# A change to a kernel

A Trainium2 kernel in raw Bass. Each change is traced through the code before it is run; then its result is given, and at the end why.

## The inputs

From the reference program:

~~~python
kernel_name = 'mk_flamingo_gated_d4_seqx_r4_63bc36'
~~~

The reference program's inputs, by name, type and shape:

~~~text
x: float32 [4, 1024, 256]
ctx_1024: float32 [4, 77, 256]
mask_BxSxS2_ik1: int32 [4, 1024, 77]
g_xattn: float32 [4]
g_ffn: float32 [4]
L0_xattn_Wq: float32 [256, 256]
L0_xattn_bq: float32 [256]
L0_xattn_Wk: float32 [256, 256]
L0_xattn_bk: float32 [256]
L0_xattn_Wv: float32 [256, 256]
L0_xattn_bv: float32 [256]
L0_xattn_Wo: float32 [256, 256]
L0_xattn_bo: float32 [256]
L0_ffn_prototypes: float32 [32, 256]
L0_ffn_B: float32 [32, 16, 256]
L0_ffn_A: float32 [32, 256, 16]
L0_ffn_bias: float32 [32, 256]
L0_ffn_temp: float32 []
L1_xattn_w_kv: float32 [256, 2048]
L1_xattn_w_q: float32 [256, 1024]
L1_xattn_w_out1: float32 [1024, 256]
L1_xattn_w_out2: float32 [256, 256]
L1_xattn_gamma: float32 [256]
L1_ffn_w_gate: float32 [1024, 256]
L1_ffn_w_up: float32 [1024, 256]
L1_ffn_w_down: float32 [256, 1024]
L2_xattn_Wk1: float32 [16, 256, 16]
L2_xattn_Wv1: float32 [16, 256, 16]
L2_xattn_Wq1: float32 [16, 256, 16]
L2_xattn_Wo1: float32 [256, 256]
L2_xattn_bo1: float32 [256]
L2_xattn_Wk2: float32 [16, 256, 16]
L2_xattn_Wv2: float32 [16, 256, 16]
L2_xattn_Wq2: float32 [16, 256, 16]
L2_xattn_Wo2: float32 [256, 256]
L2_xattn_bo2: float32 [256]
L2_xattn_Wf: float32 [256, 256]
L2_xattn_bf: float32 [256]
L2_xattn_g1: float32 [256]
L2_xattn_b1: float32 [256]
L2_xattn_g2: float32 [256]
L2_xattn_b2: float32 [256]
L2_xattn_g3: float32 [256]
L2_xattn_b3: float32 [256]
L2_ffn_router_indices: int32 [512, 2]
L2_ffn_routing_weights: float32 [512, 8]
L2_ffn_gate_up_proj: float32 [8, 256, 512]
L2_ffn_gate_up_proj_bias: float32 [8, 512]
L2_ffn_down_proj: float32 [8, 256, 256]
L2_ffn_down_proj_bias: float32 [8, 256]
L3_xattn_Wq: float32 [256, 256]
L3_xattn_bq: float32 [256]
L3_xattn_Wk: float32 [256, 256]
L3_xattn_bk: float32 [256]
L3_xattn_Wv: float32 [256, 256]
L3_xattn_bv: float32 [256]
L3_ffn_gate_kernel: float32 [256, 8]
L3_ffn_w0_kernel: float32 [8, 256, 512]
L3_ffn_w1_kernel: float32 [8, 256, 512]
L3_ffn_wo_kernel: float32 [8, 512, 256]
~~~

## The kernel

This version passes the check below. Parts that the changes do not touch are left out, as marked.

~~~python
from contextlib import ExitStack
import concourse.bass as bass
from concourse import mybir
import numpy as np
P = 128
D = 256
KD = D // P
B, S = 4, 1024
T = B * S // P
TB = S // P
CH = 4
CT = CH * P
NC = 77
H = 16
HH = 8
HK = HH * NC
BK = HK // 2
KCH = -(-HK // P)
KLAST = HK - (KCH - 1) * P
UN = 2 * CH
PBUF = 4
# ... lines 22 to 28 left out
VEC = ["L0_xattn_bo", "L1_xattn_gamma", "L2_xattn_bo1", "L2_xattn_bo2", "L2_xattn_bf",
       "L2_xattn_g1", "L2_xattn_b1", "L2_xattn_g2", "L2_xattn_b2", "L2_xattn_g3", "L2_xattn_b3", "L3_xattn_bv"]
WEIGHTS = {"L0": ["L0_Wq", "L0_Wk", "L0_Wv", "L0_Wo"],
# ... lines 32 to 39 left out
COL = ["L0_xattn_bq", "L0_xattn_bk", "L0_xattn_bv", "L3_xattn_bq", "L3_xattn_bk"]
class Count:
    def __init__(self, sem, start=0):
        self.sem, self.base, self.k = sem, start, 0
# ... lines 44 to 48 left out
class Chip:
    def __init__(self, nc, ctx):
        self.nc, self.ctx = nc, ctx
    def keep(self, name, shape, dt=F32):
        return self.ctx.enter_context(self.nc.sbuf_tensor(name, shape, dt))
# ... lines 54 to 62 left out
    def load(self, sp, names, dram):
        for name in names:
            sp.dma_start(self.w[name], dram[name]).then_inc(self.w_in[name], 16)
    def settle(self, eng):
        eng.sem_inc(self.settled[str(eng.engine)], 1)
    def col(self, name):
        n = COL.index(name)
        return self.cols[:, 2 * n:2 * n + 2]
    def vec(self, name):
        n = VEC.index(name)
# ... lines 73 to 79 stand in the diff
    with ExitStack() as ctx:
        raw_gates = ctx.enter_context(nc.sbuf_tensor("raw_gates", [P, 2 * B], F32))
        gates_in = ctx.enter_context(nc.semaphore("gates_in"))
        zeroed = ctx.enter_context(nc.semaphore("zeroed"))
# ... lines 84 to 104 stand in the diff
            nc.gpsimd.memset(chip.neghalf[:], -0.5)
            nc.gpsimd.memset(chip.half[:], 0.5)
            nc.gpsimd.memset(chip.ones[:], 1.0)
            pool.wait_ge(zeroed, 1)
            nc.gpsimd.affine_select(out=chip.ident[:], in_=chip.ident[:], compare_op=ALU.not_equal, fill=1.0,
# ... lines 110 to 138 left out
def context_stage(chip, dram, kind):
# ... lines 140 to 146 left out
    with ExitStack() as ctx:
        def sb(name, shape, dt=F32):
            return ctx.enter_context(nc.sbuf_tensor(f"{kind}_{name}", shape, dt))
        def sem(name):
            return ctx.enter_context(nc.semaphore(f"{kind}_{name}"))
        S_ps = [ctx.enter_context(nc.psum_tensor(f"{kind}_scores{i}", [P, 2, 512], F32)) for i in range(2)]
        T_ps = ctx.enter_context(nc.psum_tensor(f"{kind}_turned", [P, 1024], F32))
        R_ps = [ctx.enter_context(nc.psum_tensor(f"{kind}_ring{i}", [P, 512], F32)) for i in range(2)]
        ctx_rep = sb("ctx_rep", [P, KD, HK])
        xn = sb("xn", [P, CH, D])
        xT = sb("xT", [P, 2 if fold else 1, KD, CT])
        prob = sb("prob", [P, PBUF, HK])
        probT = sb("probT", [P, 2, 2, KCH, CT])
# ... lines 160 to 193 left out
        rep_done, rep_free = sem("rep_done"), sem("rep_free")
        blocks_done = sem("blocks_done")
        pairs_done = sem("pairs_done")
        stats_done, rstd_done, xn_done, xn_free = sem("stats_done"), sem("rstd_done"), sem("xn_done"), sem("xn_free")
        ring_full, ring_free = sem("ring_full"), sem("ring_free")
        s_full = sem("s_full")
        shifted, exp_done, inv_done, p_done = sem("shifted"), sem("exp_done"), sem("inv_done"), sem("p_done")
        t_full, t_free = sem("t_full"), sem("t_free")
# ... lines 202 to 210 left out
        def rows(c):
            return P if c < KCH - 1 else KLAST
        at = {}
# ... lines 214 to 230 left out
        def _(pe):
            ring = Count(ring_full)
            stepfree = Count(ring_free)
            def bank():
                pe.wait_ge(ring_free, stepfree.up())
                return R_ps[(stepfree.k - 1) % 2]
# ... lines 237 to 385 left out
        def _(act):
# ... lines 387 to 389 left out
            def filled():
                act.wait_ge(ring_full, full.up())
                return R_ps[(full.k - 1) % 2]
# ... lines 393 to 474 left out
        def _(dve):
# ... lines 476 to 484 left out
            first = step.k
            PER = {"L0": 51, "L1": 36, "L2": 32}[kind]
# ... lines 487 to 596 left out
        def _(pool):
# ... lines 598 to 608 left out
            first = step.k
            PER = {"L0": 6, "L1": 6, "L2": 0}[kind]
            BEFORE = 0 if kind == "L2" else 1
            def batch(b, more):
# ... lines 613 to 633 left out
                def out(j, piece):
# ... lines 635 to 642 left out
                    if kind == "L0":
                        pool.wait_ge(ring_free, AHEAD + b * RINGS + 2 + at["res", j, more])
# ... lines 645 to 664 left out
        if kind == "L2":
            @block.sync
            def _(sp):
                sp.sem_inc(x_done, 1)
                def load(g):
                    sp.wait_ge(xn_free, g + 1)
                    chip.settle(sp)
                    sp.dma_start(xn[:], dram["a"][:, bass.ds(g * CH, CH), :]).then_inc(xn_done, 16)
                def batch(b, more):
# ... lines 674 to 676 left out
                    for j in range(2):
                        sp.wait_ge(ring_free, AHEAD + b * RINGS + 2 + at["res", j, more])
# ... lines 679 to 687 left out
def attend_stage(chip, dram, kind):
# ... lines 689 to 692 left out
    masked = normed = kind == "L0"
    G, UNITS = T // CH, 2 * T
    BIG = -1e30
    with ExitStack() as ctx:
        def sb(name, shape, dt=F32):
            return ctx.enter_context(nc.sbuf_tensor(f"{kind}_{name}", shape, dt))
        def sem(name):
            return ctx.enter_context(nc.semaphore(f"{kind}_{name}"))
        S_ps = [ctx.enter_context(nc.psum_tensor(f"{kind}_scores{i}", [P, 2, 512], F32)) for i in range(2)]
        T_ps = ctx.enter_context(nc.psum_tensor(f"{kind}_turned", [P, 1024], F32))
        R_ps = [ctx.enter_context(nc.psum_tensor(f"{kind}_ring{i}", [P, 512], F32)) for i in range(2)]
# ... lines 704 to 712 stand in the diff
            stat, mv, rs, ve = sb("stat", [P, 2, CH, 6]), sb("mv", [P, 2, CH, 2]), sb("rs", [P, 2, CH]), sb("ve", [P, 2, CH])
            nm, nb = sb("nm", [P, 2, CH]), sb("nb", [P, 2, CH])
            gvec = sb("gvec", [P, D])
# ... lines 716 to 722 stand in the diff
        s_full, shifted, exp_done, inv_done, p_done = sem("s_full"), sem("shifted"), sem("exp_done"), sem("inv_done"), sem("p_done")
        t_full, t_free = sem("t_full"), sem("t_free")
# ... lines 725 to 739 stand in the diff
                if b:
                    sp.wait_ge(masks_done, b)
# ... lines 742 to 764 stand in the diff
                sp.wait_ge(stored, 16 * G)
        @block.tensor
        def _(pe):
            if masked:
                pe.wait_ge(chip.loaded, N_LOADED)
            for name in WEIGHTS[kind]:
# ... lines 771 to 814 stand in the diff
                            pe.wait_ge(masks_done, b + 1)
                pe.wait_ge(shifted, U + 1)
                if masked:
                    for a in range(2):
                        nc.tensor.matmul(S_ps[U % 2][:, a, 0:BK], identb[:], wide(maskb[:, b % 2, g % 2 * CH + i, :].unsqueeze(1), [P, 4, NC]),
                                         start=True, stop=False)
                for a in range(2):
                    mm = nc.tensor.matmul(S_ps[U % 2][:, a, 0:BK], qT[64 * a:64 * a + 64, g % 2, hf, i * P:(i + 1) * P],
                                          kblk[64 * a:64 * a + 64, b % 2, hf, :, :].rearrange("p h k -> p (h k)"), start=not masked, stop=True)
                mm.then_inc(s_full, 1)
# ... lines 825 to 858 stand in the diff
            for s in range(UNITS + UN):
# ... lines 860 to 862 left out
                if g + 1 < G:
# ... lines 864 to 867 left out
                if g >= 1:
# ... lines 869 to 872 left out
                    if u == 6:
                        combine(g - 1, 1)
# ... lines 875 to 901 stand in the diff
                    nc.scalar.activation(qT[:, g % 2, m, :], o[:], ACT.Copy).then_inc(ring_free, 1)
            def exp(U):
                act.wait_ge(shifted, U + 3)
                nc.scalar.activation(prob[:, U % PBUF, :], prob[:, U % PBUF, :], ACT.Exp, scale=scale).then_inc(exp_done, 1)
            def turn(U):
                g, u = divmod(U, UN)
                i, hf = u // 2, u % 2
                act.wait_ge(t_full, U + 1)
# ... lines 910 to 922 stand in the diff
                    nc.scalar.activation(res[:, i, :], o[:, 0:D], ACT.Identity, scale=gate).then_inc(ring_free, 1)
                else:
                    if g and i == 0:
                        act.wait_ge(stored, 16 * g)
                    nc.scalar.activation(res[:, i, :], o[:, 0:D], ACT.Copy).then_inc(ring_free, 1)
            def normalise(g, i):
                j = g % 2
# ... lines 930 to 936 stand in the diff
            for i in range(CH if normed else 0):
                normalise(0, i)
            turn_x(0)
            for i in range(CH if normed else 0):
# ... lines 941 to 943 left out
            for s in range(UNITS + UN):
# ... lines 945 to 952 left out
                if g >= 1:
# ... lines 954 to 957 left out
                    if u == 6:
                        combine(g - 1, 1)
                        combine(g - 1, 2)
                    if u == 7:
                        combine(g - 1, 3)
                if normed and g + 2 < G and 3 <= u <= 6:
                    normalise(g + 2, u - 3)
                if 0 <= s - LAG < UNITS:
                    turn(s - LAG)
        @block.vector
        def _(dve):
# ... lines 969 to 972 left out
            def stats(g, half):
# ... lines 974 to 976 left out
                if half:
                    link(ins)
                    chip.settle(dve)
                    for i in range(CH):
# ... lines 981 to 996 stand in the diff
                ins.then_inc(blocks_done, 1)
# ... lines 998 to 1000 left out
            def unit(U):
                dve.wait_ge(s_full, U + 1)
                s = S_ps[U % 2][:, :, 0:BK].rearrange("p a (h k) -> p a h k", k=NC)
                m = mx[:, U % 2, :].rearrange("p (a h) -> p a h", a=2)
                link(nc.vector.tensor_reduce(m, s, AX.X, ALU.max))
                if U >= PBUF:
                    dve.wait_ge(t_full, U - PBUF + 1)
                nc.vector.tensor_tensor(prob[:, U % PBUF, :].rearrange("p (a h k) -> p a h k", a=2, k=NC), s,
                                        wide(m.unsqueeze(3), [P, 2, 4, NC]), ALU.subtract).then_inc(shifted, 1)
            def total(U):
                dve.wait_ge(exp_done, U + 1)
                link(nc.vector.tensor_reduce(sm[:, U % 4, :], prob[:, U % PBUF, :].rearrange("p (h k) -> p h k", k=NC), AX.X, ALU.add))
                nc.vector.reciprocal(rc[:, U % 4, :], sm[:, U % 4, :]).then_inc(inv_done, 1)
            if masked:
                dve.wait_ge(chip.loaded, N_LOADED)
            for g in range(2 if normed else 0):
# ... lines 1017 to 1025 stand in the diff
                g, u = divmod(s, UN)
                if s < UNITS:
# ... lines 1028 to 1030 left out
                if normed and g + 2 < G:
                    if g == 0 and u == 0:
# ... lines 1033 to 1038 stand in the diff
                    elif masked:
                        masks(g // 2 + 1)
        @block.gpsimd
        def _(pool):
# ... lines 1043 to 1046 left out
            def rstd(g):
                j = g % 2
                pool.wait_ge(stats_done, g + 1)
                chip.settle(pool)
                link(nc.gpsimd.tensor_scalar(ve[:, j, :], mv[:, j, :, 1], 1e-5, None, ALU.add))
                link(nc.gpsimd.tensor_scalar(nm[:, j, :], mv[:, j, :, 0], -1.0, None, ALU.mult))
                link(nc.gpsimd.tensor_tensor(rs[:, j, :], ve[:, j, :], chip.neghalf[:, 0:CH], ALU.pow))
                nc.gpsimd.tensor_tensor(nb[:, j, :], nm[:, j, :], rs[:, j, :], ALU.mult).then_inc(rstd_done, 1)
            def divide(U):
                pool.wait_ge(inv_done, U + 1)
                nc.gpsimd.tensor_tensor(prob[:, U % PBUF, :].rearrange("p (h k) -> p h k", k=NC),
                                        prob[:, U % PBUF, :].rearrange("p (h k) -> p h k", k=NC),
# ... lines 1059 to 1075 stand in the diff
            replicate()
            if normed:
                link(nc.gpsimd.tensor_scalar(gvec[:], chip.vec("L0_xattn_bo"), 1.0, gate, ALU.mult, ALU.mult))
                rstd(0)
                rstd(1)
            for s in range(UNITS + UN + 4):
                g, u = divmod(s, UN)
                if 0 <= s - 2 < UNITS:
                    divide(s - 2)
                if normed and g + 2 < G and u == 2:
                    rstd(g + 2)
                if normed:
                    if 1 <= g <= G and u == 7:
                        update(g - 1, 0)
                    if g >= 2 and u < 3:
                        update(g - 2, u + 1)
def pipelined(eng, phases, n=T, unroll=2, ring=2, order=None):
    order = order or range(len(phases))
    depth = len(phases) - 1
    lead = depth + ring + (-depth - ring) % unroll
    def step(s, static):
        for k in order:
# ... lines 1098 to 1113 left out
class Links:
    def __init__(self, eng, sem, per, n=T, start=0, order=None):
        self.eng, self.sem, self.per, self.n, self.start = eng, sem, per, n, start
        self.order = list(order or range(len(per)))
# ... lines 1118 to 1122 left out
    def __call__(self, ins):
        self.k += 1
        ins.then_inc(self.sem, 1)
        self.eng.wait_ge(self.sem, self.value + self.k)
# ... lines 1127 to 1130 left out
def experts_stage(chip, dram):
    nc, w = chip.nc, chip.w
    NE, R = 32, 512
    RK = R // P
    gate = chip.gates[:, B:B + 1]
    with ExitStack() as ctx:
        def sb(name, shape, dt=F32):
            return ctx.enter_context(nc.sbuf_tensor(f"L0F_{name}", shape, dt))
        def sem(name):
            return ctx.enter_context(nc.semaphore(f"L0F_{name}"))
# ... lines 1141 to 1146 left out
        xn, xT = sb("xn", [P, 2, D]), sb("xT", [P, 2, KD, P])
# ... lines 1148 to 1153 left out
        G, Gb = sb("G", [P, 2, NE]), sb("Gb", [P, 2, NE])
# ... lines 1155 to 1157 left out
        s = {n: sem(n) for n in names}
        block = ctx.enter_context(nc.Block())
# ... lines 1160 to 1165 stand in the diff
                pe.wait_ge(chip.w_in[name], 16)
            pe.wait_ge(s["pre"], 1)
# ... lines 1168 to 1186 left out
            def turn_h(t, p):
# ... lines 1188 to 1193 left out
                nc.tensor.transpose(gT_ps[:, 0:P], G[:, p, :], chip.ident[:]).then_inc(s["gT_full"], 1)
# ... lines 1195 to 1204 left out
        def _(act):
            for n in ("xT_free", "d_free", "hT_free", "gT_free", "o_free"):
                act.sem_inc(s[n], 1)
            def copy_x(t, p):
# ... lines 1209 to 1212 left out
                nc.scalar.activation(xT[:, p, :, :].rearrange("p k t -> p (k t)"), xT_ps[:, 0:D], ACT.Copy).then_inc(s["xT_free"], 1)
            def distance(t, p):
                act.wait_ge(s["d_full"], t + 1)
                act.wait_ge(s["G_done"], t + 1)
                nc.scalar.activation(dist[:, p, :], d_ps[:, 0:NE], ACT.Copy, scale=2.0).then_inc(s["d_free"], 1)
# ... lines 1218 to 1220 left out
            def copy_h(t, p):
                act.wait_ge(s["hT_full"], t + 1)
                nc.scalar.activation(hT[:, p, :, :].rearrange("p k t -> p (k t)"), hT_ps[:], ACT.Copy).then_inc(s["hT_free"], 1)
                act.wait_ge(s["gT_full"], t + 1)
                nc.scalar.activation(gT[:, p, :], gT_ps[:, 0:P], ACT.Copy).then_inc(s["gT_free"], 1)
# ... lines 1226 to 1319 left out
def ternary_stage(chip, dram):
# ... lines 1321 to 1325 left out
    with ExitStack() as ctx:
        def sb(name, shape, dt=F32):
            return ctx.enter_context(nc.sbuf_tensor(f"L1F_{name}", shape, dt))
        def sem(name):
            return ctx.enter_context(nc.semaphore(f"L1F_{name}"))
# ... lines 1331 to 1340 left out
        xn, xq, xqb, xT = sb("xn", [P, 2, D]), sb("xq", [P, 2, D]), sb("xqb", [P, 2, D], BF16), sb("xT", [P, 2, KD, P], BF16)
# ... lines 1342 to 1350 left out
        order = ("gate", "up", "down")
# ... lines 1352 to 1535 left out
def routed_stage(chip, dram):
    nc = chip.nc
    E, F, SEQ = 8, 256, 512
    NT = SEQ // P
    N = NT * E
    gate = chip.gates[:, B + 2:B + 3]
    with ExitStack() as ctx:
        def sb(name, shape, dt=F32):
            return ctx.enter_context(nc.sbuf_tensor(f"L2F_{name}", shape, dt))
# ... lines 1545 to 1553 left out
        xn, xT = sb("xn", [P, NT, D]), sb("xT", [P, NT, KD, P])
# ... lines 1555 to 1562 left out
        def _(sp):
# ... lines 1564 to 1566 left out
            for e in range(E):
                cols = slice(e * 2 * F, (e + 1) * 2 * F)
# ... lines 1569 to 1694 left out
def single_stage(chip, dram):
    nc, w = chip.nc, chip.w
    NCP = 80
    gate = chip.gates[:, 3:4]
    with ExitStack() as ctx:
        def sb(name, shape, dt=F32):
            return ctx.enter_context(nc.sbuf_tensor(f"L3_{name}", shape, dt))
# ... lines 1702 to 1707 left out
        xn, xT = sb("xn", [P, 2, D]), sb("xT", [P, 2, KD, P])
# ... lines 1709 to 1714 left out
        NU = 8
# ... lines 1716 to 1760 left out
            def values(t, q):
                pe.wait_ge(s["pT_free"], t + 2)
                pe.wait_ge(s["o_free"], t + 4)
                nc.tensor.matmul(o_ps[:, 0:D], pT[:, q % 2, :], v[:].rearrange("k b d -> k (b d)")[:, bass.ds((t - q) * (D // NU), D)],
                                 start=True, stop=True).then_inc(s["o_full"], 1)
# ... lines 1766 to 1854 left out
def self_stage(chip, dram):
# ... lines 1856 to 1861 left out
    QUADS = H // 4
    VC = HD + 1
    STEPS = [(0, kt) for kt in range(TB // 2)] + [(1, kt) for kt in range(TB)]
    NS = len(STEPS)
    PEAKS = [(i, hs) for i in range(TB) for hs in (((0, 1), (2, 3)) if i < TB // 2 else ((0,), (1,), (2,), (3,)))]
    NP = len(PEAKS)
    SHARE = ((0, 0, 0, 2, 7, 5, 4, 3, 3, 0, 0, 0), (3, 2, 1, 2, 4, 4, 3, 3, 2, 0, 0, 0))
    TURN_AT = 9
    with ExitStack() as ctx:
        def sb(name, shape, dt=F32):
            return ctx.enter_context(nc.sbuf_tensor(f"L2S_{name}", shape, dt))
# ... lines 1873 to 1880 left out
        xT = sb("xT", [P, KD, S])
# ... lines 1882 to 1967 left out
            def load(b, q, which, cols, sem):
                t = {"q": q6, "k": k6}[which]
                chip.settle(sp)
                src = dram["parts"][bass.ds(b * 2 + (0 if which == "q" else 1), 1)]
                for slot, n, p in ((0, 3, 0), (3, 2, 0 if which == "q" else 1), (5, 1, 0 if which == "q" else 2)):
                    sp.dma_start(t[slot * HD:(slot + n) * HD, q % 2, :, cols],
                                 src[:, q, p:p + n, :, :, cols].rearrange("o p d h s -> (o p d) h s")).then_inc(sem, 16)
# ... lines 1975 to 2124 left out
                def values(q, st):
                    c, kt = STEPS[st]
                    step = (QUADS * b + q) * NS + st
                    last = 3 if c == 0 else TB - 1
                    pe.wait_ge(s["exp_done"], 4 * step + 4 + 2)
                    if kt == 0:
                        pe.wait_ge(s["o_copied"], 2 * (QUADS * b + q) + c + 1)
                    lo = low(st)
                    for j in range(4):
                        h = 4 * q + j
                        mm = nc.tensor.matmul(o_ps[32 * j:32 * j + 32, lo:512], v[:, kt, h * VC:h * VC + 32], pT[:, st % 2, j, lo:512],
                                              start=(kt == 0), stop=(kt == last))
                    mm.then_inc(s["pv_done"], 1)
# ... lines 2138 to 2225 left out
        def _(dve):
# ... lines 2227 to 2235 left out
            PER = 2 + QUADS + 2 * QUADS + 5
# ... lines 2237 to 2321 left out
        def _(pool):
# ... lines 2323 to 2332 left out
            PER = 6
# ... lines 2334 to 2372 left out
def mixture_stage(chip, dram):
    nc = chip.nc
    E, F = 8, 512
    FK = F // P
    BLOCKS = T * P * 2 // P + E - 1
    REGION = T * P + P
    NJ = BLOCKS + 1
    RING = 8
    gate = chip.gates[:, B + 3:B + 4]
    with ExitStack() as outer:
        def keep(name, shape, dt=F32):
            return outer.enter_context(nc.sbuf_tensor(f"L3F_{name}", shape, dt))
# ... lines 2385 to 2389 left out
        route_tokens(chip, dram, dict(E=E, F=F, NJ=NJ, REGION=REGION, BLOCKS=BLOCKS, RING=RING, w0=w0, w1=w1, wo=wo, where=where,
                                      share=share, table=table, weights_in=weights_in))
        clear_semaphores(nc)
        expert_blocks(chip, dram, dict(E=E, F=F, FK=FK, NJ=NJ, REGION=REGION, BLOCKS=BLOCKS, w0=w0, w1=w1, wo=wo, table=table,
                                       weights_in=weights_in))
        clear_semaphores(nc)
        combine_results(chip, dram, where, share, gate)
def route_tokens(chip, dram, a):
    nc = chip.nc
    E, F, NJ, REGION, RING = a["E"], a["F"], a["NJ"], a["REGION"], a["RING"]
    where, share, table, weights_in = a["where"], a["share"], a["table"], a["weights_in"]
    with ExitStack() as ctx:
        def sb(name, shape, dt=F32):
            return ctx.enter_context(nc.sbuf_tensor(f"L3R_{name}", shape, dt))
# ... lines 2404 to 2408 left out
        wg, before = sb("wg", [P, KD, E]), sb("before", [P, P])
        regions, steps, jota, seen = sb("regions", [P, E]), sb("steps", [P, T]), sb("jota", [1, NJ]), sb("seen", [P, 2, E])
        stat, mv, ve, rs = sb("stat", [P, 2, 6]), sb("mv", [P, 2, 2]), sb("ve", [P, 2]), sb("rs", [P, 2])
        xn, xT = sb("xn", [P, RING, D]), sb("xT", [P, 2, KD, P])
# ... lines 2413 to 2417 left out
        rows, experts, closer, hots = sb("rows", [P, 2 * T]), sb("experts", [P, 2 * T]), sb("closer", [P, E]), sb("hots", [P, 2 * T, E])
# ... lines 2419 to 2426 left out
        def _(sp):
# ... lines 2428 to 2437 left out
            for e in range(E):
                end = sp.value_load(table[0:1, 2 * NJ + e:2 * NJ + e + 1], min_val=e * REGION, max_val=e * REGION + T * P)
# ... lines 2440 to 2597 left out
def expert_blocks(chip, dram, a):
    nc = chip.nc
    E, F, FK, NJ, REGION, BLOCKS = a["E"], a["F"], a["FK"], a["NJ"], a["REGION"], a["BLOCKS"]
    w0, w1, wo, table = a["w0"], a["w1"], a["wo"], a["table"]
    with ExitStack() as ctx:
        def sb(name, shape, dt=F32):
            return ctx.enter_context(nc.sbuf_tensor(f"L3B_{name}", shape, dt))
# ... lines 2605 to 2609 left out
        xb, xT, y = sb("xb", [P, 2, D]), sb("xT", [P, 2, KD, P]), sb("y", [P, 2, D])
# ... lines 2611 to 2618 left out
        def _(sp):
            def load(j, q):
                if not (isinstance(j, int) and j < 2):
                    sp.wait_ge(s["xT_full"], j - 1)
                    chip.settle(sp)
                row = sp.value_load(table[0:1, bass.ds(j + NJ, 1)], min_val=0, max_val=E * REGION + (E - 1) * P)
                sp.dma_start(xb[:, q, :], dram["rows"][bass.ds(row, P), :]).then_inc(s[f"loaded{q}"], 16)
# ... lines 2626 to 2699 left out
def combine_results(chip, dram, where, share, gate):
    nc = chip.nc
    RING = 4
    with ExitStack() as ctx:
        got = ctx.enter_context(nc.sbuf_tensor("L3C_got", [P, RING, 2, D], F32))
        at = ctx.enter_context(nc.sbuf_tensor("L3C_at", [P, RING, 2], U32))
# ... lines 2706 to 2731 left out
def post_stage(chip, dram):
    nc, w = chip.nc, chip.w
    RING = 4
    gate = chip.gates[:, 2:3]
    with ExitStack() as ctx:
        def sb(name, shape, dt=F32):
            return ctx.enter_context(nc.sbuf_tensor(f"L2P_{name}", shape, dt))
# ... lines 2739 to 2752 left out
        def _(sp):
            def load(t, q):
                if later(t):
                    sp.wait_ge(s["c_done"], t - RING + 1)
                    chip.settle(sp)
                sp.dma_start(r[:, q, :], dram["b"][:, bass.ds(t, 1), :].rearrange("p t d -> p (t d)")).then_inc(s[f"loaded{q}"], 16)
# ... lines 2759 to 2787 left out
        def _(dve):
# ... lines 2789 to 2791 left out
            def bias(t, q):
                dve.wait_ge(s[f"loaded{q}"], (t - q) * (16 // RING) + 16)
                nc.vector.tensor_tensor(r[:, q, :], r[:, q, :], chip.vec("L2_xattn_bo2"), ALU.add).then_inc(s["biased"], 1)
# ... lines 2795 to 2811 left out
            def add(t, q):
                link.enter(6, t)
                dve.wait_ge(s["f_full"], t + 1)
                nc.vector.tensor_tensor(f[:, q, :], f_ps[q % 2][:, 0:D], chip.vec("L2_xattn_bf"), ALU.add).then_inc(s["f_taken"], 1)
# ... lines 2816 to 2832 left out
        def _(pool):
            nc.gpsimd.tensor_scalar(gain[:], chip.vec("L2_xattn_g3"), 1.0, gate, ALU.mult, ALU.mult).then_inc(s["pool_step"], 1)
            nc.gpsimd.tensor_scalar(shift[:], chip.vec("L2_xattn_b3"), 1.0, gate, ALU.mult, ALU.mult).then_inc(s["pool_step"], 1)
# ... lines 2836 to 2851 left out
def clear_semaphores(nc):
# ... lines 2853 to 2860 stand in the diff
        chip = Chip(nc, ctx)
        chip.x = chip.keep("x_sb", [P, T * D])
        chip.ident = chip.keep("ident", [P, P])
        chip.ones = chip.keep("ones", [P, P])
        chip.neghalf = chip.keep("neghalf", [P, 32])
        chip.half = chip.keep("half", [P, 32])
        chip.iota = chip.keep("iota", [P, 32])
        chip.gates = chip.keep("gates", [P, 2 * B])
# ... lines 2869 to 2875 stand in the diff
        chip.w, chip.w_in = {}, {}
        chip.zone(WEIGHTS["L1"], dram, 0)
        chip.zone(WEIGHTS["L2S"] + WEIGHTS["L2"], dram, 0)
        chip.zone(WEIGHTS["L0"] + WEIGHTS["L0F"], dram, ZONE_B)
        chip.zone(WEIGHTS["L1F"], dram, ZONE_B)
        chip.zone(WEIGHTS["L3"], dram, ZONE_B)
        for name in chip.w:
            chip.w_in[name] = ctx.enter_context(nc.semaphore("in_" + name))
        chip.queued = {n: ctx.enter_context(nc.semaphore(n)) for n in ["mrow_in"] + [f"scattered{q}" for q in range(8)] + [f"gathered{q}" for q in range(4)]}
        chip.settled = {str(e.engine): ctx.enter_context(nc.semaphore(f"settled{i}")) for i, e in enumerate((nc.vector, nc.gpsimd, nc.scalar, nc.sync, nc.tensor))}
        dram = dict(dram)
# ... lines 2887 to 2889 left out
        dram["rows"] = nc.dram_tensor("expert_rows", (8 * (T + 1) * P + 8 * P, D), F32, kind="Internal").ap()
# ... lines 2891 to 2917 left out
def lay_out(a):
    tiles = lambda m: m.reshape(T, P, m.shape[-1]).transpose(1, 0, 2)
    ins = {"x": tiles(a["x"]), "mask": tiles(a["mask_BxSxS2_ik1"]), "g_xattn": a["g_xattn"], "g_ffn": a["g_ffn"],
           "ctxT": rows_first(a["ctx_1024"].reshape(B * NC, D).T)}
    p = np.arange(P)
# ... lines 2923 to 2931 stand in the diff
        ins[n] = a[n].reshape(KD, P).T
    ins["L0_Wq"] = rows_first(a["L0_xattn_Wq"].T)
    ins["L0_Wk"] = rows_first(a["L0_xattn_Wk"].T)
    ins["L0_Wv"] = rows_first(a["L0_xattn_Wv"].T)
    ins["L0_Wo"] = rows_first(a["L0_xattn_Wo"].T)
# ... lines 2937 to 2980 left out
    dram = {k: nc.dram_tensor("in_" + k, v.shape, mybir.dt.from_np(v.dtype), kind="ExternalInput").ap()
            for k, v in arrays.items()}
# ... lines 2983 to 2986 left out
~~~

## The check

Each version is built for the chip and then run in the instruction-level simulator with its race detector on. The run must end, and the outputs must be finite and agree with the reference within bounds. A version can fail by a data race, a semaphore race, a deadlock, NaN or inf, wrong values, a read of memory that it has not written, or a refusal by the build. The simulator fills memory that was never written with NaN and refuses most reads of bytes that still belong to an earlier tile.

## Change 1, to the kernel above

~~~diff
--- before.py
+++ after.py
@@ -73,7 +73,7 @@
         return self.vecs[:, n * D:(n + 1) * D]
 def wide(ap, shape):
     return ap.to_broadcast(shape)
-N_LOADED = 16 * (2 + 1 + len(COL) + 1)
+N_LOADED = 16 * (2 + 2 + len(COL) + 1)
 N_FOLLOWED = 16 * (len(VEC) - 1 + B - 1)
 def load_stage(chip, dram):
     nc = chip.nc
@@ -84,21 +84,18 @@
         block = ctx.enter_context(nc.Block())
         @block.sync
         def _(sp):
+            sp.dma_start(chip.x[:, 0:CH * D].rearrange("p (t d) -> p t d", d=D), dram["x"][:, 0:CH, :]).then_inc(chip.loaded, 16)
+            sp.dma_start(chip.ctxT[:], dram["ctxT"]).then_inc(chip.loaded, 16)
+            chip.load(sp, ["L0_Wk"], dram)
+            sp.dma_start(chip.headmask[:], dram["headmask"]).then_inc(chip.loaded, 16)
+            for n, name in enumerate(COL):
+                sp.dma_start(chip.cols[:, 2 * n:2 * n + 2], dram[name]).then_inc(chip.loaded, 16)
+            chip.load(sp, ["L0_Wv", "L0_Wq"], dram)
+            sp.dma_start(chip.x[:, CH * D:TB * D].rearrange("p (t d) -> p t d", d=D), dram["x"][:, CH:TB, :]).then_inc(chip.loaded, 16)
             sp.dma_start(raw_gates[:, 0:B], dram["g_xattn"].partition_broadcast(P)).then_inc(gates_in, 16)
             sp.dma_start(raw_gates[:, B:], dram["g_ffn"].partition_broadcast(P)).then_inc(gates_in, 16)
-            sp.dma_start(chip.ctxT[:], dram["ctxT"]).then_inc(chip.loaded, 16)
-            sp.dma_start(chip.headmask[:], dram["headmask"]).then_inc(chip.loaded, 16)
             sp.dma_start(chip.vec("L0_xattn_bo"), dram["L0_xattn_bo"].partition_broadcast(P)).then_inc(chip.loaded, 16)
-            for n, name in enumerate(COL):
-                sp.dma_start(chip.cols[:, 2 * n:2 * n + 2], dram[name]).then_inc(chip.loaded, 16)
-            sp.dma_start(chip.x[:, 0:TB * D].rearrange("p (t d) -> p t d", d=D),
-                         dram["x"][:, 0:TB, :]).then_inc(chip.loaded, 16)
-            chip.load(sp, WEIGHTS["L0"], dram)
-            for b in range(1, B):
-                sp.dma_start(chip.x[:, b * TB * D:(b + 1) * TB * D].rearrange("p (t d) -> p t d", d=D),
-                             dram["x"][:, b * TB:(b + 1) * TB, :]).then_inc(chip.followed, 16)
-            for name in VEC[1:]:
-                sp.dma_start(chip.vec(name), dram[name].partition_broadcast(P)).then_inc(chip.followed, 16)
+            chip.load(sp, ["L0_Wo"], dram)
         @block.gpsimd
         def _(pool):
             nc.gpsimd.memset(chip.ident[:], 0.0).then_inc(zeroed, 1)
@@ -704,9 +701,9 @@
         xn, xT = sb("xn", [P, CH, D]), sb("xT", [P, KD, CT])
         qT = sb("qT", [P, 2, KD, CT])
         kT, kblk = sb("kT", [P, 2, B * NC]), sb("kblk", [P, 2, 2, 4, NC])
-        vmain, vleft = sb("vmain", [P, B, D]), sb("vleft", [P, B, D])
+        crep = (chip.arena[:, 0:KD * B * 3 * NC] if masked else sb("crep", [P, KD * B * 3 * NC])[:]).rearrange("p (k b n) -> p k b n", k=KD, b=B)
+        vstrip = sb("vstrip", [P, B, 2, 256])
         prob, probT = sb("prob", [P, PBUF, HK]), sb("probT", [P, 2, 2, KCH, CT])
-        crep = probT[:].rearrange("p g f c t -> p (g f c t)")[:, 0:KD * B * 2 * P].rearrange("p (k b n) -> p k b n", k=KD, b=B)
         oT, res = sb("oT", [P, 2, CT]), sb("res", [P, CH, D])
         mx, sm, rc = sb("mx", [P, 2, HH]), sb("sm", [P, 4, HH]), sb("rc", [P, 4, HH])
         if normed:
@@ -716,7 +713,7 @@
         if masked:
             mask_i, maskb, identb = sb("mask_i", [P, TB, NC], I32), sb("maskb", [P, 2, TB, NC], BF16), sb("identb", [P, P], BF16)
         mask_in, masks_done, identb_done = sem("mask_in"), sem("masks_done"), sem("identb_done")
-        blocks_done, rep_done, v_full = sem("blocks_done"), sem("rep_done"), sem("v_full")
+        blocks_done, rep_done = sem("blocks_done"), sem("rep_done")
         v_done = sem("v_done")
         stats_done, rstd_done, xn_done = sem("stats_done"), sem("rstd_done"), sem("xn_done")
         ring_full, ring_free = sem("ring_full"), sem("ring_free")
@@ -725,15 +722,23 @@
         x_done, stored = sem("x_done"), sem("stored")
         dve_step, pool_step = sem("dve_step"), sem("pool_step")
         block = ctx.enter_context(nc.Block())
-        PAIR = 2 * NC
-        def first(g):
-            return 6 + 4 * min(g, G - 1) + 6 * max(0, g - 1)
-        def front_fill(g, n):
-            return (first(g - 1) if g else 2) + n
-        def out_fill(g, n):
-            return first(g + 1) + (4 if g + 2 < G else 0) + n
-        def emptied(fill):
-            return fill + 3
+        AT, WIDTH, HEAD = (0, 32, 96, 160, 224), (32, 64, 64, 64, 32), (0, 0, 2, 4, 6)
+        ROUNDS = (((0, 0), (1, 1), (2, 2), (3, 3)), ((1, 0), (2, 1), (3, 2), (4, 3)))
+        def rows(c):
+            return P if c < KCH - 1 else KLAST
+        def ring_fills():
+            order = [("k", 0), ("k", 1), ("v", 0)] + [("x", 0, dh) for dh in range(KD)] + [("q", 0, m) for m in range(2)]
+            for g in range(G + 1):
+                if g + 1 < G:
+                    order += [("x", g + 1, dh) for dh in range(KD)] + [("q", g + 1, m) for m in range(2)]
+                if g >= 1:
+                    order += [("o", g - 1, m) for m in range(2)] + [("c", g - 1, i) for i in range(CH)]
+                if g % 2 == 0 and g // 2 + 1 < B:
+                    order += [("v", g // 2 + 1)]
+            return {use: n for n, use in enumerate(order)}
+        FILL = ring_fills()
+        def emptied(*use):
+            return FILL[use] + 3
         @block.sync
         def _(sp):
             def mask(b):
@@ -742,23 +747,29 @@
                 sp.dma_start(mask_i[:], dram["mask"][:, b * TB:(b + 1) * TB, :]).then_inc(mask_in, 16)
             def rows_in(g):
                 if g:
-                    sp.wait_ge(ring_full, front_fill(g - 1, 1) + 1)
+                    sp.wait_ge(ring_full, FILL["x", g - 1, 1] + 1)
                     chip.settle(sp)
                 sp.dma_start(xn[:], dram["a"][:, g * CH:(g + 1) * CH, :]).then_inc(xn_done, 16)
             def rows_out(g):
-                sp.wait_ge(ring_free, emptied(out_fill(g, 5)))
+                sp.wait_ge(ring_free, emptied("c", g, CH - 1))
                 chip.settle(sp)
                 sp.dma_start(dram["b"][:, g * CH:(g + 1) * CH, :], res[:]).then_inc(stored, 16)
             if masked:
                 mask(0)
-                chip.load(sp, WEIGHTS["L0F"] + WEIGHTS["L1"], dram)
+                for b in range(1, B):
+                    sp.dma_start(chip.x[:, b * TB * D:(b + 1) * TB * D].rearrange("p (t d) -> p t d", d=D),
+                                 dram["x"][:, b * TB:(b + 1) * TB, :]).then_inc(chip.followed, 16)
+                chip.load(sp, WEIGHTS["L0F"], dram)
+                for name in VEC[1:]:
+                    sp.dma_start(chip.vec(name), dram[name].partition_broadcast(P)).then_inc(chip.followed, 16)
                 for b in range(1, B):
                     mask(b)
             else:
                 rows_in(0)
+                rows_in(1)
                 for g in range(G):
-                    if g + 1 < G:
-                        rows_in(g + 1)
+                    if g + 2 < G:
+                        rows_in(g + 2)
                     if g >= 1:
                         rows_out(g - 1)
                 rows_out(G - 1)
@@ -771,44 +782,46 @@
                 pe.wait_ge(chip.w_in[name], 16)
             def bank(fill):
                 pe.wait_ge(ring_free, fill + 1)
+                for b in range(B):
+                    if fill == FILL["v", b] + 2:
+                        pe.wait_ge(v_done, b + 1)
                 return R_ps[fill % 2]
             def project():
                 for m in range(2):
-                    o = bank(m)
+                    o = bank(FILL["k", m])
                     for k in range(KD):
                         mm = nc.tensor.matmul(o[:, 0:B * NC], w[f"{kind}_Wk"][:, k, m * P:(m + 1) * P], chip.ctxT[:, k, :],
                                               start=(k == 0), stop=(k == KD - 1))
                     mm.then_inc(ring_full, 1)
-            def values():
-                pe.wait_ge(rep_done, 1)
-                for b in range(B):
-                    o = S_ps[b // 2][:, b % 2, :]
-                    for c in range(2):
-                        for k in range(KD):
-                            mm = nc.tensor.matmul(o[:, c * D:(c + 1) * D], crep[:, k, b, c * P:(c + 1) * P], w[f"{kind}_Wv"][:, k, :],
-                                                  start=(k == 0), stop=(k == KD - 1))
-                    mm.then_inc(v_full, 1)
+            def values(b):
+                o = bank(FILL["v", b])[:].rearrange("p (f n) -> p f n", f=2)
+                pe.wait_ge(rep_done, KD)
+                wv = [w[f"{kind}_Wv"][:, k, :].rearrange("p (f n) -> p f n", f=2) for k in range(KD)]
+                for c in range(KCH):
+                    start = c * P % NC
+                    for k in range(KD):
+                        mm = nc.tensor.matmul(o[:, :, AT[c]:AT[c] + WIDTH[c]], crep[:, k, b, start:start + P],
+                                              wv[k][:, :, HEAD[c] * 16:HEAD[c] * 16 + WIDTH[c]], start=(k == 0), stop=(k == KD - 1))
+                mm.then_inc(ring_full, 1)
             def turn_x(g):
                 pe.wait_ge(xn_done, (4 if normed else 16) * (g + 1))
                 for dh in range(KD):
-                    o = bank(front_fill(g, dh))
+                    o = bank(FILL["x", g, dh])
                     for i in range(CH):
                         mm = nc.tensor.transpose(o[:, i * P:(i + 1) * P], xn[:, i, dh * P:(dh + 1) * P], chip.ident[:])
                     mm.then_inc(ring_full, 1)
             def query(g, m):
                 if m == 0:
-                    pe.wait_ge(ring_free, emptied(front_fill(g, 1)))
-                o = bank(front_fill(g, 2 + m))
+                    pe.wait_ge(ring_free, emptied("x", g, 1))
+                o = bank(FILL["q", g, m])
                 for k in range(KD):
                     mm = nc.tensor.matmul(o[:], w[f"{kind}_Wq"][:, k, m * P:(m + 1) * P], xT[:, k, :], start=(k == 0), stop=(k == KD - 1))
                 mm.then_inc(ring_full, 1)
             def scores(U):
                 g, u = divmod(U, UN)
                 i, hf, b = u // 2, u % 2, g // 2
-                if U == 0:
-                    pe.wait_ge(v_done, B)
                 if u == 0:
-                    pe.wait_ge(ring_free, emptied(front_fill(g, 3)))
+                    pe.wait_ge(ring_free, emptied("q", g, 1))
                     if g % 2 == 0:
                         pe.wait_ge(blocks_done, b + 1)
                         if masked:
@@ -825,34 +838,30 @@
             def turn(U):
                 pe.wait_ge(p_done, U + 1)
                 pe.wait_ge(t_free, U + 1)
-                pairs = prob[:, U % PBUF, :].rearrange("p (j k) -> p j k", k=PAIR)
-                for j in range(4):
-                    nc.tensor.transpose(T_ps[:, j * P:(j + 1) * P], pairs[:, j, 0:P], chip.ident[:])
-                for j in range(4):
-                    mm = nc.tensor.matmul(T_ps[32 * j:32 * j + 32, 4 * P:5 * P], pairs[:, j, PAIR - 32:PAIR], chip.ident[:], start=True, stop=True,
-                                          skip_group_check=True)
+                for c in range(KCH):
+                    mm = nc.tensor.transpose(T_ps[0:rows(c), c * P:(c + 1) * P], prob[:, U % PBUF, c * P:c * P + rows(c)], chip.ident[:])
                 mm.then_inc(t_full, 1)
             def gather(g, m):
                 b = g // 2
-                o = bank(out_fill(g, m))
+                o = bank(FILL["o", g, m])
                 pe.wait_ge(t_free, 1 + UN * g + 7 + m)
-                nc.tensor.matmul(o[:], vleft[:, b, m * P:(m + 1) * P], probT[:, g % 2, m, 4, :], start=True, stop=False,
-                                 skip_group_check=True)
-                for j in range(4):
-                    mm = nc.tensor.matmul(o[32 * j:32 * j + 32, :], vmain[:, b, m * P + 32 * j:m * P + 32 * j + 32], probT[:, g % 2, m, j, :],
-                                          start=False, stop=True, skip_group_check=True)
+                for n, strips in enumerate(ROUNDS):
+                    for c, j in strips:
+                        at = AT[c] + 32 * j - 16 * HEAD[c]
+                        mm = nc.tensor.matmul(o[32 * j:32 * j + 32, :], vstrip[0:rows(c), b, m, at:at + 32], probT[0:rows(c), g % 2, m, c, :],
+                                              start=(n == 0), stop=(n == 1), skip_group_check=True)
                 mm.then_inc(ring_full, 1)
             def combine(g, i):
                 if i == 0:
-                    pe.wait_ge(ring_free, emptied(out_fill(g, 1)))
-                o = bank(out_fill(g, 2 + i))
+                    pe.wait_ge(ring_free, emptied("o", g, 1))
+                o = bank(FILL["c", g, i])
                 for k in range(KD):
                     mm = nc.tensor.matmul(o[:, 0:D], oT[:, k, i * P:(i + 1) * P], w[f"{kind}_Wo"][:, k, :], start=(k == 0), stop=(k == KD - 1))
                 mm.then_inc(ring_full, 1)
             if masked:
                 pe.wait_ge(identb_done, 1)
             project()
-            values()
+            values(0)
             turn_x(0)
             query(0, 0)
             query(0, 1)
@@ -875,27 +884,28 @@
                         combine(g - 1, 2)
                     if u == 7:
                         combine(g - 1, 3)
+                if u == 7 and g % 2 == 0 and g // 2 + 1 < B:
+                    values(g // 2 + 1)
                 if 0 <= s - LAG < UNITS:
                     turn(s - LAG)
         @block.scalar
         def _(act):
             act.sem_inc(ring_free, 2)
-            act.sem_inc(t_free, 1)
             def filled(fill):
                 act.wait_ge(ring_full, fill + 1)
                 return R_ps[fill % 2]
             def project():
                 for m in range(2):
-                    o = filled(m)
+                    o = filled(FILL["k", m])
                     if masked:
                         nc.scalar.activation(kT[:, m, :], o[:, 0:B * NC], ACT.Identity, bias=chip.col("L0_xattn_bk")[:, m:m + 1]).then_inc(ring_free, 1)
                     else:
                         nc.scalar.activation(kT[:, m, :], o[:, 0:B * NC], ACT.Copy).then_inc(ring_free, 1)
             def turn_x(g):
                 for dh in range(KD):
-                    nc.scalar.activation(xT[:, dh, :], filled(front_fill(g, dh))[:], ACT.Copy).then_inc(ring_free, 1)
+                    nc.scalar.activation(xT[:, dh, :], filled(FILL["x", g, dh])[:], ACT.Copy).then_inc(ring_free, 1)
             def query(g, m):
-                o = filled(front_fill(g, 2 + m))
+                o = filled(FILL["q", g, m])
                 if masked:
                     nc.scalar.activation(qT[:, g % 2, m, :], o[:], ACT.Identity, bias=chip.col("L0_xattn_bq")[:, m:m + 1]).then_inc(ring_free, 1)
                 else:
@@ -910,13 +920,13 @@
                 nc.scalar.activation(probT[:, g % 2, hf, :, i * P:(i + 1) * P], T_ps[:, 0:KCH * P].rearrange("p (c t) -> p c t", t=P),
                                      ACT.Copy).then_inc(t_free, 1)
             def gather(g, m):
-                o = filled(out_fill(g, m))
+                o = filled(FILL["o", g, m])
                 if masked:
                     nc.scalar.activation(oT[:, m, :], o[:], ACT.Identity, bias=chip.col("L0_xattn_bv")[:, m:m + 1]).then_inc(ring_free, 1)
                 else:
                     nc.scalar.activation(oT[:, m, :], o[:], ACT.Copy).then_inc(ring_free, 1)
             def combine(g, i):
-                o = filled(out_fill(g, 2 + i))
+                o = filled(FILL["c", g, i])
                 if masked:
                     if g:
                         act.wait_ge(x_done, CH * (g - 1) + i + 1)
@@ -930,7 +940,7 @@
                 if i == 0:
                     act.wait_ge(rstd_done, g + 1)
                     if g:
-                        act.wait_ge(ring_full, front_fill(g - 1, 1) + 1)
+                        act.wait_ge(ring_full, FILL["x", g - 1, 1] + 1)
                 nc.scalar.activation(xn[:, i, :], chip.x[:, (CH * g + i) * D:(CH * g + i + 1) * D], ACT.Identity, bias=nb[:, j, i:i + 1],
                                      scale=rs[:, j, i:i + 1]).then_inc(xn_done, 1)
             project()
@@ -981,16 +991,17 @@
                         ins = nc.vector.bn_aggr(mv[:, j, i, :], stat[:, j, i, :])
                     ins.then_inc(stats_done, 1)
             def values(b):
-                dve.wait_ge(v_full, b + 1)
-                o = S_ps[b // 2][:, b % 2, :].rearrange("p (c j a d) -> p c j a d", c=2, a=2, d=16)
-                nc.vector.tensor_tensor(vmain[:, b, :].rearrange("p (j a d) -> p j a d", a=2, d=16), o[:, 0],
-                                        wide(chip.headmask[:, HH + 6:HH + 8].unsqueeze(1).unsqueeze(3), [P, HH, 2, 16]), ALU.mult)
-                o = S_ps[b // 2][:, b % 2, D:2 * D].rearrange("p (f h d) -> p f h d", f=2, d=16)
-                nc.vector.tensor_tensor(vleft[:, b, :].rearrange("p (f h d) -> p f h d", f=2, d=16), o,
-                                        wide(chip.headmask[:, HH + 8:HH + 16].unsqueeze(1).unsqueeze(3), [P, 2, HH, 16]), ALU.mult).then_inc(v_done, 1)
+                dve.wait_ge(ring_full, FILL["v", b] + 1)
+                if FILL["v", b]:
+                    dve.wait_ge(ring_free, FILL["v", b] + 2)
+                nc.vector.tensor_tensor(vstrip[:, b].rearrange("p f (h d) -> p f h d", d=16),
+                                        R_ps[FILL["v", b] % 2][:].rearrange("p (f h d) -> p f h d", f=2, d=16),
+                                        wide(chip.headmask[:, HH + 6:HH + 22].unsqueeze(1).unsqueeze(3), [P, 2, 16, 16]), ALU.mult).then_inc(v_done, 1)
+                dve.wait_ge(v_done, b + 1)
+                dve.sem_inc(ring_free, 1)
             def blocks(b):
                 if b == 0:
-                    dve.wait_ge(ring_free, emptied(1))
+                    dve.wait_ge(ring_free, emptied("k", 1))
                 for m in range(2):
                     ins = nc.vector.tensor_tensor(kblk[:, b % 2, m], wide(kT[:, m, b * NC:(b + 1) * NC].unsqueeze(1), [P, 4, NC]),
                                                   wide(chip.headmask[:, HH + 2:HH + 6].unsqueeze(2), [P, 4, NC]), ALU.mult)
@@ -1017,9 +1028,9 @@
                 stats(g, 0)
                 stats(g, 1)
             blocks(0)
-            for b in range(B):
-                values(b)
+            values(0)
             dve.sem_inc(shifted, 2)
+            nc.vector.memset(T_ps[96:P, (KCH - 1) * P:KCH * P], 0.0).then_inc(t_free, 1)
             if masked:
                 masks(0)
             for s in range(UNITS + 1):
@@ -1033,6 +1044,8 @@
                         dve.wait_ge(chip.followed, N_FOLLOWED)
                     if u < 2:
                         stats(g + 2, u)
+                if u == 0 and g % 2 and g // 2 + 1 < B:
+                    values(g // 2 + 1)
                 if g + 2 < G and u == 4:
                     if g % 2:
                         blocks((g + 1) // 2)
@@ -1059,17 +1072,13 @@
                                         wide(rc[:, U % 4, :].unsqueeze(2), [P, HH, NC]), ALU.mult).then_inc(p_done, 1)
             def update(g, i):
                 x = chip.x[:, (CH * g + i) * D:(CH * g + i + 1) * D]
-                pool.wait_ge(ring_free, emptied(out_fill(g, 2 + i)))
+                pool.wait_ge(ring_free, emptied("c", g, i))
                 link(nc.gpsimd.tensor_tensor(res[:, i, :], res[:, i, :], gvec[:], ALU.add))
                 nc.gpsimd.tensor_tensor(x, x, res[:, i, :], ALU.add).then_inc(x_done, 1)
             def replicate():
-                ctxs = chip.ctxT[:].rearrange("p k (b n) -> p k b n", n=NC)
                 for k in range(KD):
-                    nc.gpsimd.tensor_copy(crep[:, k, :, 0:NC], ctxs[:, k])
-                    nc.gpsimd.tensor_copy(crep[:, k, :, NC:P], ctxs[:, k, :, 0:P - NC])
-                    ins = nc.gpsimd.tensor_copy(crep[:, k, :, P:].rearrange("p b (j n) -> p b j n", n=32),
-                                                wide(ctxs[:, k, :, NC - 32:NC].unsqueeze(2), [P, B, 4, 32]))
-                ins.then_inc(rep_done, 1)
+                    nc.gpsimd.tensor_copy(crep[:, k].rearrange("p b (j n) -> p b j n", n=NC),
+                                          wide(chip.ctxT[:, k, :].rearrange("p (b n) -> p b n", n=NC).unsqueeze(2), [P, B, 3, NC])).then_inc(rep_done, 1)
             if masked:
                 nc.gpsimd.tensor_copy(identb[:], chip.ident[:]).then_inc(identb_done, 1)
                 pool.wait_ge(chip.loaded, N_LOADED)
@@ -1160,6 +1169,7 @@
         @block.sync
         def _(sp):
             sp.dma_start(tinv[:], dram["L0F_temp"].partition_broadcast(P)).then_inc(s["temp_in"], 16)
+            chip.load(sp, WEIGHTS["L1"], dram)
         @block.tensor
         def _(pe):
             for name in WEIGHTS["L0F"]:
@@ -2853,8 +2863,13 @@
     with nc.Block() as block:
         @block.gpsimd
         def _(pool):
-            for number in sorted(set(nc.released_uncleared_semaphores)):
-                pool.sem_clear(range(number, number + 1))
+            numbers = sorted(set(nc.released_uncleared_semaphores))
+            for n in numbers:
+                if n - 1 not in numbers:
+                    end = n
+                    while end in numbers:
+                        end += 1
+                    pool.sem_clear(range(n, end))
 def build(nc, dram):
     ctx = ExitStack()
     with ctx:
@@ -2869,7 +2884,7 @@
         chip.vecs = chip.keep("vecs", [P, len(VEC) * D])
         chip.cols = chip.keep("cols", [P, 2 * len(COL)])
         chip.ctxT = chip.keep("ctxT_sb", [P, KD, B * NC])
-        chip.headmask = chip.keep("headmask_sb", [P, HH + 2 + 4 + 2 + HH])
+        chip.headmask = chip.keep("headmask_sb", [P, HH + 2 + 4 + 16])
         chip.loaded = ctx.enter_context(nc.semaphore("loaded"))
         chip.followed = ctx.enter_context(nc.semaphore("followed"))
         chip.arena = chip.keep("weights", [P, ARENA])
@@ -2923,9 +2938,9 @@
     head = (p[:, None] // 16 == np.arange(HH)[None]).astype(np.float32)
     pair = (p[:, None] // 64 == np.arange(2)[None]).astype(np.float32)
     quad = (p[:, None] // 16 % 4 == np.arange(4)[None]).astype(np.float32)
-    own = (p[:, None] >= NC) == np.arange(2)[None]
-    odd = (np.arange(HH)[None] == p[:, None] // 32 * 2 + 1) & (p[:, None] % 32 >= P - (2 * NC - 32))
-    ins["headmask"] = np.concatenate([head, pair, quad, own, odd], 1).astype(np.float32)
+    slots = np.array([(c, h) for c, hs in enumerate(((0, 1), (0, 1, 2, 3), (2, 3, 4, 5), (4, 5, 6, 7), (6, 7))) for h in hs])
+    own = (slots[None, :, 0] * P + p[:, None]) // NC == slots[None, :, 1]
+    ins["headmask"] = np.concatenate([head, pair, quad, own], 1).astype(np.float32)
     for n in VEC:
         ins[n] = a[n]
     for n in COL:
~~~

### Trace

1. Hunks in order.
 - `N_LOADED` gains 16. `load_stage` reorders its loads, splits x(b=0) in two, and drops the `followed` loads.
 - `attend_stage` buffers: `crep` moves to the arena (masked) or its own buffer, and `vstrip` replaces `vmain`/`vleft`. `v_full` goes. `FILL` replaces `front_fill`/`out_fill`.
 - sync: `rows_in` runs one group further ahead. The `followed` loads arrive and the L1 weights leave.
 - PE: `values(b)` becomes a ring fill, `turn` makes five transposes, `gather` works in strips.
 - ACT: the initial `t_free` is dropped.
 - DVE: `values` reads the ring, and a `T_ps` memset is added.
 - Pool: new `replicate`. `experts_stage` loads L1, `sem_clear` takes runs, `headmask` has 30 columns.

2. Load counts. `loaded` receives x0, ctxT, headmask, 5 COL, x rest and bo: 10 DMAs = 160. `N_LOADED` = 16*(2+2+5+1) = 160. `followed` receives 3 x parts and 11 vectors = 14*16, and `N_FOLLOWED` = 16*(11+3) agrees. DVE waits for it at g=0, u=0, before `stats(2, 0)`. ACT reads x of group 2 only behind `rstd_done`, which follows those stats. All four L0 weights are still loaded.

3. Does `crep` in the arena meet a DMA? It covers floats 0 to 2*4*3*77 = 1848. The L1 zone starts at 0, but L1 is now loaded in `experts_stage`, a later block. L0 and L0F sit at `ZONE_B`, whose value is left out. L1 alone presumably takes four matrices of 2048 floats each and one of 512 below it. The L1 stage still waits on `w_in`, which is kept alive across stages.

4. Value geometry. Chunk starts `c*P % NC` are 0, 51, 25, 76, 50; the largest end is 76+128 = 204, below 231. Chunk heads: rows 0-127 hold heads 0,1; 128-255 hold 1-3; 256-383 hold 3,4; 384-511 hold 4-6; 512-615 hold 6,7. All lie inside the slots. Widths 32+64+64+64+32 = 256, and the mask has 2+4+4+4+2 = 16 slots at columns 14:30 of 30. In `values` each chunk's start clears bits in the bank, but earlier chunks are already complete and their data stays, as the Trainium skill's PSUM page states.

5. Gather. Values of `at` in round 0: (0,0) 0, (1,1) 64, (2,2) 96+64-32=128, (3,3) 160+96-64=192, giving heads 0/1, 2/3, 4/5, 6/7. Round 1: 32, 96, 160, 224, the same heads. Heads 2,3 span rows 154-307, chunks 1 and 2; heads 6,7 span 462-615, chunks 3 and 4. Coverage is complete. Each strip j is its own 32-partition quadrant, so the four starts of round 0 clear only their own bits; round 1 adds. K of 104 for chunk 4 matches `rows`.

6. Is `T_ps` rows 104-127 of chunk 4 read unwritten? ACT copies all partitions of 640 columns. The DVE memset covers partitions 96-127, columns 512-639, and carries the `t_free` increment for which PE's first `turn` waits. It replaces the removed ACT increment, so counts hold. Transposes then overwrite only up to 103.

7. Ring order. FILL: k 0,1; v0 2; x0 3,4; q0 5,6; x1 7,8; q1 9,10; v1 11; x2 12,13; q2 14,15; o0 16,17; c0 18-21; v2 32. PE calls `values(1)` at s=7 after the group-1 front, in FILL order. The older formulas gave the same front-then-out order. DVE consumes v1 at s=8, v2 at s=24, v3 at s=40.

8. Two engines now raise `ring_free`. DVE's increment for v1 follows `ring_free >= 13`, so waits up to 13 (for example `emptied("q", 1, 1)`) cannot be met early. In the lines shown nothing orders ACT's increment for fill 12 against DVE's for fill 11. `bank(13)` waits for 14, which by count alone either may provide. Can PE overwrite bank 1 under DVE's read? `fill == FILL["v", b] + 2` adds `v_done >= 2`, and that closes the data hazard. The next wait, `emptied("x", 2, 1)` = 16, needs all three of 11, 12, 13. Whether the detector objects to the wait for 14 in itself is open; its protected data is ordered. The same form occurs at fill 4 for v0.

9. Pool and sync waits: `emptied("c", 2, 3)` = 34, with v2 = 32. DVE adds only after 34, and ACT's fill 33 needs `bank(33)`, which also waits for 34. No early pass.

10. Deadlock at s=8? PE in `bank(13)` needs DVE past `unit(8)`, which needs `scores(8)` and `turn(4)`. `scores(8)` waits for 13, not for v1. If the left-out loop issues scores first and LAG is at most 3, `turn(4)` is already issued. The loop lines and LAG are left out, so this is not settled by print.

11. `vstrip` for b is ready before its gather: v_done 2 is waited in period 1, while b=1 is gathered from period 3.

12. `rows_in` ahead: `rows_in(3)` waits for `turn_x(2)` in period 1, then `rows_out(0)`; the combine that needs `stored` 16 is in period 2. Each load follows PE's read of the previous one, so `xn_done` never has two loads in flight. No cycle.

13. Space. The unmasked stage gains 7392 bytes for `crep`. The passing masked stage carried 2464+2464+256+1024+384 = 6592 bytes the unmasked one lacks, so the new peak is about 800 bytes above one that fitted. The arena size is left out and the total cannot be formed. `sem_clear` runs cover the same numbers once each. The memset starts at partition 96 for 32 partitions, in PSUM with 4-byte elements, on DVE: legal.

14. Weighing. Arithmetic, masks, fills and loads all agree. The riskiest new access is PE's refill of the bank DVE reads in `values`, closed by `pe.wait_ge(v_done, b + 1)`. What remains is the ambiguous `ring_free` wait at v+2 (a semaphore race if the detector flags it), and less so the unseen LAG. The forecast is a pass.

Verdict before the run: it passes the check (chance of passing: 64 in 100).

### Result

The version failed with a semaphore race.

~~~text
SemaphoreRace: Activation (I-1396) increments semaphore 160:L0_ring_free from 5 to 6 and is not ordered after PE (I-158)'s wait for it >= 5, which can be met by DVE (I-1911) (incremented it to 5) and also by this update: on hardware the wait may pass after either.
~~~

## Trying a fix

Step 8 left this open. In the message, PE's wait for 5 is `bank(4)`, DVE's increment to 5 empties v0, and Activation's to 6 empties fill 3. The repair must put fill v+1's increment behind DVE's; `filled` covers all four b at once.

~~~diff
--- before.py
+++ after.py
@@ -894,4 +894,7 @@
             def filled(fill):
                 act.wait_ge(ring_full, fill + 1)
+                for b in range(B):
+                    if fill == FILL["v", b] + 1:
+                        act.wait_ge(ring_free, emptied("v", b))
                 return R_ps[fill % 2]
             def project():
~~~

Each ACT increment after a value fill now follows DVE's, and DVE's already follows the ACT increments before it, so `ring_free` rises in one order and counts stay the same. The new risk is a cycle at s=8, where ACT waits for DVE's `values(1)`; PE's `bank(13)` already needs the same event. The unseen LAG and loop order, and faults in later stages that this one hid, hold the chance down. Chance of passing: 77 in 100.

The patched version deadlocked.

~~~text
DeadlockException: Deadlock detected!
simulate(): machine quiescent with 22 timeline(s) still parked — deadlock:
  core 0 I-124: parked on SemWait { wait: SyncWait { sync_type: semaphore, id: 151, ant_name: Some("L0_masks_done"), wait_mode: sem_ge_imm, wait_value: Some(3), wait_reg: None }, receive_overhead_ns: 0 }
  core 0 I-1450: parked on SemWait { wait: SyncWait { sync_type: semaphore, id: 160, ant_name: Some("L0_ring_free"), wait_mode: sem_ge_imm, wait_value: Some(14), wait_reg: None }, receive_overhead_ns: 8 }
  core 0 I-1452: parked on DeviceAcquire { device: Engine { engine: Activation, component: WAIT_STAGE }, role: OTHER, parts: DeviceParts { mask: 65535, mode: 0 } }
  core 0 I-1454: parked on DeviceAcquire { device: Engine { engine: Activation, component: WAIT_STAGE }, role: OTHER, parts: DeviceParts { mask: 65535, mode: 0 } }
[cut]
~~~

### A second try, on top of the first

The run shows no semaphore race any more; the stop in its place is a wait cycle. The parked wait for `ring_free` >= 14 is the first patch's wait at fill 12, and only DVE's increment for v1 brings 14. DVE drains v1 at s=8, behind `unit(8)`, which needs `t_full` >= 5, that is `turn(4)`. PE calls `turn` last in a step, and its own `bank(13)` in `turn_x(2)` waits for `v_done` >= 2. If LAG is 4, `turn(4)` comes after that wait. A left-out ACT order that puts `exp(7)` after fill 12 would close a like cycle. PE fills v1 at s=7, so DVE should drain it in that step, before anything of group 2's front is awaited. The message is cut, so which cycle closed is likely, not shown.

~~~diff
--- before.py
+++ after.py
@@ -1048,5 +1048,5 @@
                     if u < 2:
                         stats(g + 2, u)
-                if u == 0 and g % 2 and g // 2 + 1 < B:
+                if u == 7 and g % 2 == 0 and g // 2 + 1 < B:
                     values(g // 2 + 1)
                 if g + 2 < G and u == 4:
~~~

DVE now drains v1, v2 and v3 at s=7, 23 and 39, right after PE's fills. For v1 it needs only `unit(7)`, `turn(3)` and fill 10. For v2 it waits for 34, so for ACT's combine of fill 31 at s=23, which `unit(23)` already precedes. Counts stay, and the first patch keeps the order. The left-out LAG and ACT order, and any fault in the later stages, remain the risk. Chance of passing: 77 in 100.

The patched version passed the check.

The pass confirms both patches together: `ring_free` rises in one order, and the cycle is gone. It does not show which cycle had closed; LAG and the `exp(7)` order were guesses at left-out lines. The pair cures the fault and gives up the overlap of ACT's copy of fill v+1 with DVE's masking. "needs only `unit(7)`, `turn(3)` and fill 10" omits PE's fill 11, `ring_full` >= 12, and whatever the left-out lines of that step wait for. The first try's "must" is too strict: an increment for fill v+1 ordered after PE's wait at fill v+2 would have been safe too. The patched version was not run on a chip.

## Why change 1 failed

The deciding rule, that different increments must not be able to meet one wait, comes from the message. For a `>=` wait, an increment that it did not count, but whose amount could meet it in place of a counted one, is safe only behind the wait or behind the counted increments. Before the change the value products went through `S_ps` under `v_full`, outside the ring, so DVE released no fill of it.

The deadlock has its own rule: no engine may wait for a slot while the engine that empties it still needs something that the waiting engine does only after that wait. The runs do not show whether the first patch's wait closed the cycle or the failing version already held it.

On a chip the ambiguous count appears harmless (not run). Fill 4 reuses the bank of fill 2, and `pe.wait_ge(v_done, b + 1)` held PE until DVE had read it. Fill 13 is covered in the same way, and the next exact wait, `emptied("x", 0, 1)` = 7, needs all five fills. Only the checker objects.

The trace in hindsight. Step 8 had the fault in hand: "The same form occurs at fill 4 for v0", and the wait for 14 that "either may provide". It then left the checker's view open because "its protected data is ordered". Step 14 turned that open point into a pass. The check lists a semaphore race apart from a data race, and it asks which increment can meet the wait, not whether the data is ordered. Comparing `bank(3)` = 4 with `bank(4)` = 5 would have shown that nothing holds ACT's fill 3 copy behind DVE's increment or behind PE's wait for 5.

Step 9 has a wrong number: `emptied("c", 2, 3)` is 45, since that fill is 42. The value 34 belongs to `emptied("c", 1, 3)`, fill 31. Its conclusion still holds there, because DVE waits for 34 before it releases v2 and `bank(33)` waits for 34 too.

Step 10 asked about a deadlock at s=8 and rightly left it unsettled. The first try, which added a wait on ACT, did deadlock; the patched version drains v1 at s=7 and passes. No run tested the failing version past its race, so its own answer to step 10 stays open.

To carry over. When a ring's release semaphore gains a second incrementing engine, check every wait at or just past that engine's slot for a count that either engine can supply. An extra wait that protects the data does not make that count unambiguous to the race detector. Before adding a wait that orders the two engines, check that the incrementing one can reach its increment without anything that the other does only after the new wait.
